# A change to a kernel

A Trainium2 kernel in raw Bass. Each change is traced through the code before it is run; then its result is given, and at the end why.

## The inputs

From the reference program:

~~~python
kernel_name = 'mk_gps_d1_gnn_r32_90b7ad'
~~~

The reference program's inputs, by name, type and shape:

~~~text
x: float32 [3125, 256]
src: int32 [50000]
dst: int32 [50000]
L0_gnn_W1: float32 [256, 512]
L0_gnn_b1: float32 [512]
L0_gnn_g1: float32 [512]
L0_gnn_bt1: float32 [512]
L0_gnn_W2: float32 [512, 256]
L0_gnn_b2: float32 [256]
L0_gnn_g2: float32 [256]
L0_gnn_bt2: float32 [256]
L0_gnn_eps_gin: float32 []
L0_mix_Wq: float32 [4, 256, 256]
L0_mix_Wk: float32 [4, 256, 256]
L0_mix_Wv: float32 [4, 256, 256]
L0_mix_Wo: float32 [4, 256, 256]
L0_mix_bo: float32 [4, 256]
L0_mix_ln1_g: float32 [4, 256]
L0_mix_ln1_b: float32 [4, 256]
L0_mix_W1: float32 [4, 256, 1024]
L0_mix_b1: float32 [4, 1024]
L0_mix_W2: float32 [4, 1024, 256]
L0_mix_b2: float32 [4, 256]
L0_mix_ln2_g: float32 [4, 256]
L0_mix_ln2_b: float32 [4, 256]
L0_ffn_router_w: float32 [8, 256]
L0_ffn_w1: float32 [8, 256, 256]
L0_ffn_b1: float32 [8, 256]
L0_ffn_w2: float32 [8, 256, 256]
L0_ffn_b2: float32 [8, 256]
~~~

## The kernel

This version passes the check below. Parts that the changes do not touch are left out, as marked.

~~~python
from contextlib import ExitStack
import concourse.bass as bass
from concourse import mybir
F32 = mybir.dt.float32
F16 = mybir.dt.float16
I32 = mybir.dt.int32
U32 = mybir.dt.uint32
ALU = mybir.AluOpType
ACT = mybir.ActivationFunctionType
AX = mybir.AxisListType.X
ds = bass.ds
N, D, L, E = 3125, 256, 4, 8
P = 128
TT = 125
TG = 5
GT = TT * TG
NG = N // GT
NT = N // TT
KC = D // P
FF = 4 * D
FC = FF // P
HEADS, DH = 8, 32
SCALE = DH ** -0.25
EPS = 1e-5
EDGES = 50000
ER = EDGES // TT
# ... lines 27 to 33 stand in the diff
GF = 2 * D
GC = GF // P
W_UP = 64.0
K_UP = 256.0
C_DOWN = 1.0 / (W_UP * K_UP)
PARTS = ((0, 375), (375, 250))
PAIRS = ((0, 250), (250, 250), (500, 125))
PASSES = ((0, 0), (0, 1), (1, 0))
QV0, K0, WO0, WA = 0, KC * 2 * D, KC * 3 * D, 2050
W10, W20, WB = 0, KC * FF, 4100
WAS, WBS = WA // NG, WB // NG
NPRM = 6 * KC + FC
MWC = 8195
MWS = MWC // NG
def build(nc, a):
    ctx = ExitStack()
    with ctx:
        def sb(name, shape, dt):
            return ctx.enter_context(nc.sbuf_tensor(name, shape, dt))
        def sem(name):
            return ctx.enter_context(nc.semaphore(name))
        X = sb("X", [TT, NT * D], F32)
        Z = sb("Z", [TT, (NT + 1) * D], F32)
        ft32 = sb("FT", [P, KC * N], F32)[:, :]
        FT = ft32.bitcast(F16).rearrange("p (s c n) -> p s c n", s=2, c=KC)
        KV = sb("KV", [P, 12800], F32)
        WAs = sb("WAs", [P, 2, WA], F16)
        wb32 = sb("WBs", [P, WB], F32)[:, :]
        hid32 = sb("HID", [P, FC * GT], F32)[:, :]
        WBs = wb32.bitcast(F16).rearrange("p (s n) -> p s n", s=2)
        HID = hid32.bitcast(F16).rearrange("p (s c n) -> p s c n", s=2, c=FC)
        H1 = sb("H1", [TT, TG, D], F32)
        QS = sb("QS", [TT, TG, D], F32)
        H2 = QS
        QN = sb("QN", [TT, TG, D], F32)
        STA = sb("STA", [P, WAS], F32)
        STB = sb("STB", [P, WBS], F32)
        BIAS = sb("BIAS", [2 * L, 2 * D], F16)
        SEL = sb("SEL", [2 * L, L, TT], F16)
        PRM = sb("PRM", [P, NPRM], F32)
        PR0 = sb("PR0", [P, 2 * KC], F32)
        IDF = sb("IDF", [P, P], F32)
        MASK = sb("MASK", [P, P], F32)
        EPSB = sb("EPSB", [TT, 2], F32)
        EXPO = sb("EXPO", [P, 8], F32)
        QMX = sb("QMX", [TT, TG, HEADS], F32)
        QSUM = sb("QSUM", [TT, TG, HEADS], F32)
        RINV = sb("RINV", [TT, TG, HEADS], F32)
        KMX = sb("KMX", [P, KC, 3], F32)
        KM = sb("KM", [P, KC], F32)
        NKB = sb("NKB", [P, KC], F32)
        KDIF = sb("KDIF", [P, KC], F32)
        FAC = sb("FAC", [P, KC], F32)
        KSG = sb("KSG", [P, KC, 3], F32)
        KS = sb("KS", [P, KC], F32)
        RKS = sb("RKS", [P, KC], F32)
        CTXA = hid32[:, 3500:3500 + KC * P].rearrange("p (c n) -> p c n", c=KC)
        CTXM = hid32[:, 3200:3200 + KC * P].rearrange("p (c n) -> p c n", c=KC)
        CTX = hid32[:, 4000:4000 + KC * P].bitcast(F16).rearrange("p (s c n) -> p s c n", s=2, c=KC)
        M = sb("M", [P, 2, KC, D], F16)
        V0 = 11400
        V = KV[:TT, V0:V0 + TG * D].bitcast(F16).rearrange("p (s n) -> p s n", s=2)
        KE = hid32[:, 0:KC * GT].rearrange("p (c n) -> p c n", c=KC)
        KT = hid32[:TT, KC * GT:KC * GT + 2 * TG * P].bitcast(F16).rearrange(
            "p (s m j c) -> p s m j c", s=2, m=KC, j=TG)
        XIN = QS
        DSTI, DSTF = KV[:TT, 0:ER].bitcast(I32), KV[:TT, ER:2 * ER]
        EDGI = hid32[:, 2750:2750 + NT + 1].bitcast(I32)
        EDGF = sb("EDGF", [P, NT + 1], F32)[:, :]
        JUNK = KV[:TT, 2 * ER:2 * ER + NT * ER // 2].bitcast(F16).rearrange("p (t n) -> p t n", t=NT)
        XNH = KV[:TT, 12800 - N // TT * D:12800].bitcast(F16)
        ONES = hid32[:, 2800:2800 + P]
        CNT = sb("CNT", [TT, NT + 1], F32)
        SEG = sb("SEG", [P, NT + 1], F32)
        SEGI = sb("SEGI", [P, NT + 1], I32)
        GRI = sb("GRI", [P, NT], I32)
        GRF = hid32[:, 2400:2400 + 5 * (NT + 1)].rearrange("p (k t) -> p k t", k=5)
        KIDI = sb("KIDI", [P, 2], I32)
# ... lines 112 to 157 left out
        class Unit:
            def __init__(self, k):
# ... lines 160 to 164 left out
                self.stats = sem(f"ln{k}_stats")
# ... lines 166 to 168 left out
                self.turned = sem(f"ln{k}_turned")
                self.hi = sem(f"ln{k}_hi")
                self.lo = sem(f"ln{k}_lo")
        UX, U1, U2, U3 = Unit("x"), Unit("1"), Unit("2"), Unit("3")
        names = """edge_consts dst_float list_step bn_step x_loaded xn_hl_hi xn_hl_lo xn_stored z_init ctx_scl fac ctx_turned k_sum consts consts0 prm0_loaded prm_loaded wa_loaded wa_used wa_split wb_loaded wb_used wb_split k_mm k_max v_hi q_max qv_mm qv_evac q_exp q_sum q_rinv q_norm q_turned q_hi q_lo ke ke_turned kt_hi kt_lo ctx_zero ctx_mm ctx_acc ctx_lo m_mm m_hi m_lo ao_mm ao_evac f1_mm g_hi g_lo f2_mm f2_evac eps_ready out_stored held dst_loaded cnt cnt_mm g_list list_ready consts1 bias_step oh_loc oh_done agg_mm agg_add gw_loaded zs z_turned zt t_mm t_evac t_stat bn_mv bn_b xhl_loaded xhl_used th_relu th_hi th_lo y_mm y_evac y_stat r_relu r_turned x1 x_in_loaded x_in_used x_plus mw_loaded mw_used mw_split rw_lo x_tok log_mm log rt comb cbg cb_turned ct cb_mm cb_add e1_mm eg_hi eg_lo e2_mm e_out""".split()
        S = {n: sem(n) for n in names}
# ... lines 175 to 177 left out
        def by_twos(engine, body):
            with engine.Fori(0, NG // 2) as i:
# ... lines 180 to 182 left out
        def hold(engine, semaphore, value):
            engine.wait_ge(semaphore, value)
            engine.sem_inc(S["held"], 1)
# ... lines 186 to 190 left out
        def _(sp):
            sp.dma_start(X[:, 0:TG * D].rearrange("p (j d) -> p j d", j=TG),
                         a["x"][0:GT, :].rearrange("(j p) d -> p j d", j=TG)).then_inc(S["x_loaded"], 16)
# ... lines 194 to 197 left out
            def load_x(g):
                sp.dma_start(X[:, ds(g * (TG * D), TG * D)].rearrange("p (j d) -> p j d", j=TG),
                             a["x"].rearrange("(g j p) d -> g p j d", g=NG, j=TG)[ds(g, 1)]
                             .rearrange("a p j d -> p (a j) d")).then_inc(S["x_loaded"], 16)
# ... lines 202 to 212 left out
            with sp.Fori(0, NG - 1) as g:
                sp.wait_ge(S["x_loaded"], 16 * g + 16)
                load_x(g + 1)
            with sp.Fori(0, NG - 1) as g:
# ... lines 217 to 228 left out
            with sp.Fori(0, L) as l:
                sp.wait_ge(U1.lo, 15 * l + 13)
# ... lines 231 to 238 left out
                with sp.Fori(1, NG) as g:
# ... lines 240 to 244 left out
                with sp.Fori(0, NG - 1) as g:
# ... lines 246 to 255 left out
            with sp.Fori(0, NG) as g:
# ... lines 257 to 267 left out
            with sp.Fori(0, NG) as g:
                sp.wait_ge(S["mw_used"], g + 1)
                sp.dma_start(STM, a["mw"][:, ds(g, 1), :].rearrange("p a c -> p (a c)")).then_inc(S["mw_loaded"], 16)
            with sp.Fori(0, NG) as g:
# ... lines 272 to 277 left out
        def _(pool):
# ... lines 279 to 282 left out
            def rstd(U, u):
                hold(pool, U.moments, (u + 1) * TG)
# ... lines 285 to 306 left out
            rstd(UX, 0)
# ... lines 308 to 312 left out
            hold(pool, S["consts1"], 1)
# ... lines 314 to 324 left out
            def split_a(i, g):
                hold(pool, S["wa_split"], 3 * i + 1)
# ... lines 327 to 330 left out
                hold(pool, S["wa_split"], 3 * i + 3)
                pool.sem_inc(S["wa_used"], 1)
            def split_b(i, g):
                hold(pool, S["wb_split"], 3 * i + 1)
# ... lines 335 to 338 left out
                hold(pool, S["wb_split"], 3 * i + 3)
                pool.sem_inc(S["wb_used"], 1)
            with pool.Fori(0, NG - 1) as g:
                rstd(UX, g + 1)
                rstd(U1, g)
                split_a(g, g)
            rstd(U1, NG - 1)
            split_a(NG - 1, NG - 1)
            def gathers(n, slots):
                for r in slots:
                    pool.wait_ge(idx_loaded[r], 16 * n + 16)
                    hold(pool, S["agg_mm"], n * RING + r + 1)
# ... lines 351 to 355 left out
            hold(pool, S["xn_stored"], 16 * NG)
            gathers(0, range(EXTRA))
            with pool.Fori(0, L) as l:
# ... lines 359 to 369 left out
                with pool.Fori(1, NG) as g:
# ... lines 371 to 373 left out
                gathers(l * NG, range(4, RING))
                with pool.Fori(0, NG - 1) as g:
                    n = l * NG + g
                    gathers(n + 1, range(0, 4))
                    rstd(U2, n + 1)
                    gathers(n + 1, range(4, RING))
                    rstd(U1, n + NG)
                    split_a(n + NG, g)
                split_a(l * NG + 2 * NG - 1, NG - 1)
                gathers(l * NG + NG, range(EXTRA))
                rstd(U1, l * NG + 2 * NG - 1)
            def bn_scales(i, chunks, g0, b0):
                pool.wait_ge(S["bn_mv"], (GC, GC + KC)[i])
                pool.tensor_scalar(BVE[:, 0, :chunks], BMV[:, :chunks, 1], 1.0, EPS, ALU.mult, ALU.add).then_inc(S["bn_step"], 1)
                pool.wait_ge(S["bn_step"], 4 * i + 1)
                pool.tensor_tensor(BVE[:, 1, :chunks], BVE[:, 0, :chunks], EXPO[:, :chunks], ALU.pow).then_inc(S["bn_step"], 1)
                pool.wait_ge(S["bn_step"], 4 * i + 2)
                pool.tensor_tensor(BVE[:, 2, :chunks], BVE[:, 1, :chunks], GPR[:, g0:g0 + chunks], ALU.mult).then_inc(S["bn_step"], 1)
                pool.wait_ge(S["bn_step"], 4 * i + 3)
                pool.tensor_tensor(BVE[:, 0, :chunks], BVE[:, 2, :chunks], BMV[:, :chunks, 0], ALU.mult).then_inc(S["bn_step"], 1)
                pool.wait_ge(S["bn_step"], 4 * i + 4)
                pool.tensor_tensor(BVE[:, 3, :chunks], GPR[:, b0:b0 + chunks], BVE[:, 0, :chunks], ALU.subtract).then_inc(S["bn_b"], 1)
            pool.wait_ge(S["gw_loaded"], 80)
            pool.tensor_scalar(RWF[:, 1, :], RWF[:, 0, :], W_UP, 0.0, ALU.mult, ALU.add).then_inc(S["rw_lo"], 1)
            pool.wait_ge(S["rw_lo"], 1)
            pool.tensor_copy(RW[:, 0, :], RWF[:, 1, :]).then_inc(S["rw_lo"], 1)
            pool.wait_ge(S["rw_lo"], 2)
            pool.tensor_tensor(RW[:, 1, :], RWF[:, 1, :], RW[:, 0, :], ALU.subtract).then_inc(S["rw_lo"], 1)
            hold(pool, U1.h, (L + 1) * NT)
            pool.sem_inc(S["x_in_used"], 1)
            with pool.Fori(0, NG) as g:
                xg = X[:, ds(g * TG * D, TG * D)].rearrange("p (j d) -> p j d", j=TG)
                pool.wait_ge(S["x_in_loaded"], 16 * g + 16)
                pool.tensor_tensor(xg, xg, XIN[:, :, :], ALU.add).then_inc(S["x_plus"], 1)
                hold(pool, S["x_plus"], g + 1)
                pool.sem_inc(S["x_in_used"], 1)
            bn_scales(0, GC, GC, 2 * GC)
            bn_scales(1, KC, 3 * GC + KC, 3 * GC + 2 * KC)
            def add_tokens(g):
                xg = X[:, ds(g * TG * D, TG * D)].rearrange("p (j d) -> p j d", j=TG)
                pool.wait_ge(U3.h, (g + 1) * TG)
                pool.tensor_tensor(xg, xg, H1[:, :, :], ALU.add).then_inc(S["x_tok"], 1)
            rstd(U3, 0)
            with pool.Fori(1, NG) as g:
                add_tokens(g - 1)
                rstd(U3, g)
            add_tokens(NG - 1)
        @block.tensor
        def _(pe):
            pe.sem_inc(S["q_turned"], 1)
            pe.sem_inc(S["ke_turned"], 2)
            pe.sem_inc(S["ctx_mm"], 2)
            for c in ("y_mm", "cb_mm"):
                pe.sem_inc(S[c], 1)
            pe.sem_inc(S["r_turned"], 1)
            pe.sem_inc(S["z_turned"], 1)
            pe.sem_inc(S["agg_mm"], RING)
            for U in (U1, U2, U3):
                pe.sem_inc(U.turned, 1)
            def turn(U, u, H, free, pairs=(0, 1, 2)):
                for i in pairs:
                    off, w = PAIRS[i]
                    pe.wait_ge(U.h, u * TG + (2 * i + 2 if i < 2 else TG))
                    if i in free:
                        pe.wait_ge(*free[i])
                    for t in range(w // TT):
                        for c in range(KC):
                            last = pe.transpose(PT[:, i % 2, c * 250 + t * TT:c * 250 + (t + 1) * TT],
                                                H[:, 2 * i + t, c * P:(c + 1) * P], IDF[:TT, :TT])
                    last.then_inc(U.turned, 1)
            def mm3(out, lhs, rhs, chunks, more=False):
                for k in range(chunks):
                    for s, (x, y) in enumerate(PASSES):
                        last = pe.matmul(out, lhs(x, k), rhs(y, k), start=(k == 0 and s == 0),
                                         stop=(not more and k == chunks - 1 and s == len(PASSES) - 1))
                return last
            pe.wait_ge(S["consts"], 10)
            turn(U1, 0, H1, {2: (U1.lo, 2)})
            pe.wait_ge(S["cnt"], NT - 1)
            pe.matmul(TM[:, 0, 0:NT + 1], ONES[:TT], CNT[:, :], start=True, stop=True).then_inc(S["cnt_mm"], 1)
            turn(U1, 1, H1, {0: (U1.lo, 4), 2: (U1.lo, 5)})
            pe.wait_ge(S["g_list"], 6)
            pe.matmul(TM[:, 1, :], ONES, DIAG.rearrange("p w h n -> p (w h n)"), start=True, stop=True).then_inc(S["cnt_mm"], 1)
            pe.wait_ge(S["list_ready"], 3)
            with pe.Fori(2, NG - 1) as g:
                turn(U1, g, H1, {0: (U1.lo, g * 3 + 1), 2: (U1.lo, g * 3 + 2)})
            def bias(out, l, w):
                return pe.matmul(out, SEL[:, ds(l, 1), :].rearrange("p a c -> p (a c)"), BIAS[:, w * D:(w + 1) * D],
                                 start=False, stop=True)
            def k_product(l, g, n):
                pe.wait_ge(U1.lo, 3 * n + 4)
                pe.wait_ge(S["kt_lo"], KC * n + KC)
                for m in range(KC):
                    for p, (off, w) in enumerate(PARTS):
                        mm3(FFP[:, 2 * m + p, :w],
                            lambda x, k: WAs[:, x, K0 + k * D + m * P:K0 + k * D + (m + 1) * P],
                            lambda y, k: ft(y, k, g * GT + off, w), KC).then_inc(S["k_mm"], 1)
            def qv_product(l, g, n, tiles=range(TG)):
                for j in tiles:
                    if j != 1:
                        pe.wait_ge(S["qv_evac"], n * TG + 1 + (j - 1 if j else 0))
                    mm3(TM[:TT, j % 2, :], lambda x, k: ft(x, k, g * GT + j * TT, TT),
                        lambda y, k: WAs[:, y, QV0 + k * 2 * D:QV0 + (k + 1) * 2 * D], KC).then_inc(S["qv_mm"], 1)
            def turn_q(n, pairs=(0, 1, 2)):
                for i in pairs:
                    off, w = PAIRS[i]
                    pe.wait_ge(S["q_norm"], n * TG + (2 * i + 2 if i < 2 else TG) + 1)
                    if i != 1:
                        pe.wait_ge(S["q_lo"], n * 3 + 1 + (1 if i else 0))
                    for t in range(w // TT):
                        for c in range(KC):
                            last = pe.transpose(PT[:, i % 2, c * 250 + t * TT:c * 250 + (t + 1) * TT],
                                                QN[:, 2 * i + t, c * P:(c + 1) * P], IDF[:TT, :TT])
                    last.then_inc(S["q_turned"], 1)
            def attention_out(l, g, n, first, second):
                for j in range(TG):
                    if j == 0:
                        pe.wait_ge(*first)
                        pe.wait_ge(S["q_lo"], 3 * n + 4)
                    if j == 1:
                        pe.wait_ge(*second)
                    if j > 1:
                        pe.wait_ge(S["ao_evac"], n * TG + j)
                    mm3(TM[:TT, j % 2, :D], lambda x, k: ft(x, k, g * GT + j * TT, TT),
                        lambda y, k: M[:, y, k, :], KC, more=True)
                    bias(TM[:TT, j % 2, :D], l, 0).then_inc(S["ao_mm"], 1)
            def aggregate(n, u, free):
                pe.wait_ge(S["oh_done"], n * RING + u + 1)
                pe.wait_ge(*free)
                pe.wait_ge(gathered[u], 16 * EC * n + 16 * EC)
                for c in range(EC):
                    for s in range(2):
                        last = pe.matmul(TM[:TT, u % 2, :D], OH[:, u, c, :], GAT[:, u, c, s * D:(s + 1) * D],
                                         start=(c == 0 and s == 0), stop=(c == EC - 1 and s == 1))
                last.then_inc(S["agg_mm"], 1)
            def ff1(l, g, n, free):
                pe.wait_ge(U2.lo, 3 * n + 4)
                for m in range(FC):
                    if m >= 2:
                        pe.wait_ge(S["g_lo"], 16 * n + 2 * m - 2 + 1)
                    for p, (off, w) in enumerate(PARTS):
                        mm3(FFP[:, 2 * (m % 2) + p, :w],
                            lambda x, k: WBs[:, x, W10 + k * FF + m * P:W10 + k * FF + (m + 1) * P],
                            lambda y, k: ft(y, k, g * GT + off, w), KC).then_inc(S["f1_mm"], 1)
                    u = m - 1
                    if 0 <= u < RING:
                        aggregate(n, u, free if u < 2 else (S["agg_add"], n * RING + u))
            def ff2(l, n, j, free=None):
                if free is not None:
                    pe.wait_ge(*free)
                if j == 0:
                    pe.wait_ge(S["g_lo"], 16 * n + 17)
                elif j > 1:
                    pe.wait_ge(S["f2_evac"], n * TG + j)
                mm3(TM[:TT, j % 2, :D], lambda x, k: HID[:, x, k, j * TT:(j + 1) * TT],
                    lambda y, k: WBs[:, y, W20 + k * D:W20 + (k + 1) * D], FC, more=True)
                bias(TM[:TT, j % 2, :D], l, 1).then_inc(S["f2_mm"], 1)
            def step(l, g, n, free, before, after):
                ff1(l, g, n, free)
                banks = [(S["agg_add"], (n + 1) * RING), (S["agg_add"], (n + 1) * RING + 1)]
                if before:
                    turn(U1, n + NG - 1, H1, {0: (U2.lo, 3 * n + 4), 2: (U1.lo, 3 * (n + NG - 1) + 2)}, (0, 1))
                if after:
                    attention_out(l, g + 1, n + 1, *banks)
                    banks = [(S["ao_evac"], (n + 2) * TG + 1), None]
                if before:
                    turn(U1, n + NG - 1, H1, {2: (U1.lo, 3 * (n + NG - 1) + 2)}, (2,))
# ... lines 541 to 543 left out
                if after:
                    turn(U2, n + 1, H2, {0: (U1.lo, 3 * (n + NG) + 1), 2: (U2.lo, 3 * (n + 1) + 2)}, (0, 1))
                ff2(l, n, 3)
                if after:
                    turn(U2, n + 1, H2, {0: (U1.lo, 3 * (n + NG) + 1), 2: (U2.lo, 3 * (n + 1) + 2)}, (2,))
                ff2(l, n, 4)
            with pe.Fori(0, L) as l:
# ... lines 551 to 557 left out
                def context(n):
                    pe.wait_ge(U1.lo, 3 * (l * NG + NG) + 1)
# ... lines 560 to 572 left out
                turn(U1, u4, H1, {0: (U2.lo, 3 * l * NG + 1)}, (0, 1))
                turn_k(l * NG, 0)
                qv_product(l, 0, l * NG, (2,))
                turn(U1, u4, H1, {2: (U1.lo, 3 * u4 + 2)}, (2,))
                turn_k(l * NG, 1)
                qv_product(l, 0, l * NG, (3, 4))
                with pe.Fori(1, NG) as g:
# ... lines 580 to 606 left out
                turn(U2, n0, H2, {0: (U1.lo, 3 * (n0 + NG) + 1), 2: (U2.lo, 3 * n0 + 2)})
                step(l, 0, n0, (S["ao_evac"], (n0 + 1) * TG + 1), False, True)
                with pe.Fori(1, NG - 1) as g:
# ... lines 610 to 614 left out
            def turn_z(g):
                for i, (off, w) in enumerate(PAIRS):
                    pe.wait_ge(S["zs"], g + 1)
                    pe.wait_ge(S["zt"], 3 * g + 1 + (1 if i == 2 else 0))
                    for t in range(w // TT):
                        for c in range(KC):
                            last = pe.transpose(PT[:, i % 2, c * 250 + t * TT:c * 250 + (t + 1) * TT],
                                                H1[:, 2 * i + t, c * P:(c + 1) * P], IDF[:TT, :TT])
# ... lines 623 to 669 left out
            def logits(g):
                pe.wait_ge(U3.lo, 3 * g + 4)
# ... lines 672 to 680 left out
            for g in range(NG):
                free = {0: (U3.lo, 3 * g + 1), 2: (U3.lo, 3 * g + 2)}
                turn(U3, g, H1, free, (0, 1))
                if g + 2 < NG:
                    turn_r(g + 2, g % 2)
                turn(U3, g, H1, free, (2,))
# ... lines 687 to 725 left out
            def expert_group(g, last):
# ... lines 727 to 734 left out
                with pe.Fori(1, E // 2 - 1) as h:
# ... lines 736 to 746 left out
            with pe.Fori(0, NG - 1) as g:
# ... lines 748 to 750 left out
        def _(act):
# ... lines 752 to 756 left out
            def ln_hi(U, u, g, scale, bias, pairs=(0, 1, 2)):
                for i in pairs:
                    off, w = PAIRS[i]
                    act.wait_ge(U.turned, 3 * u + i + 2)
# ... lines 761 to 769 left out
            def rows_of_xn(g):
                for j in range(TG):
                    act.wait_ge(UX.h, g * TG + j + 1)
# ... lines 773 to 783 left out
            count_edges(range(1, NA))
            rows_of_xn(1)
            split_hi_a(1, 1)
            ln_hi(U1, 0, 0, PR0[:, 0:KC], PR0[:, KC:2 * KC])
            count_edges(range(NA, NT))
            with act.Fori(2, NG) as g:
                rows_of_xn(g)
                split_hi_a(g, g)
                ln_hi(U1, g - 1, g - 1, PR0[:, 0:KC], PR0[:, KC:2 * KC])
# ... lines 793 to 799 left out
            def phase_a(l, g, n, with_q):
# ... lines 801 to 822 left out
                def early(pairs):
                    if with_q:
                        q_hi(g - 1, n - 1, pairs)
                    else:
                        ln_hi(U1, n + NG - 1, NG - 1, PRM[:, 16:18], PRM[:, 18:20], pairs)
# ... lines 828 to 846 left out
                hold(act, S["f2_evac"], l * NG * TG + 1)
# ... lines 848 to 857 left out
            hold(act, S["xn_stored"], 16 * NG)
            with act.Fori(0, L) as l:
                n0 = l * NG
                phase_a(l, 0, n0, False)
                with act.Fori(1, NG) as g:
# ... lines 863 to 865 left out
                hold(act, S["m_mm"], l + 1)
# ... lines 867 to 873 left out
                with act.Fori(1, NG - 1) as g:
                    n = l * NG + g
                    gelu(n)
                    ln_hi(U1, n + NG - 1, g - 1, PRM[:, 0:2], PRM[:, 2:4])
# ... lines 878 to 880 left out
                ln_hi(U1, n0 + 2 * NG - 2, NG - 2, PRM[:, 0:2], PRM[:, 2:4])
# ... lines 882 to 907 left out
            def gnn2(g, u, last):
                if not last:
                    relu_hi(g + 1, 1 - u)
                for m in range(KC):
                    for p, (off, w) in enumerate(PARTS):
                        hold(act, S["y_mm"], 4 * g + 2 * m + p + 2)
# ... lines 914 to 917 left out
            hold(act, S["bn_b"], 1)
# ... lines 919 to 921 left out
            hold(act, S["th_lo"], NG * GC)
# ... lines 923 to 926 left out
            def mw_hi(g):
                hold(act, S["mw_loaded"], 16 * g + 16)
                act.activation(MW[:, 0, ds(g * MWS, MWS)], STM, ACT.Copy, scale=W_UP).then_inc(S["mw_split"], 1)
            def tokens_hi(g):
                for i, (off, w) in enumerate(PAIRS):
                    act.wait_ge(U3.turned, 3 * g + i + 2)
                    act.activation(FT[:, 0, :, ds(g * GT + off, w)],
                                   PT[:, i % 2, 0:500].rearrange("p (c w) -> p c w", c=KC)[:, :, :w],
                                   ACT.Copy).then_inc(U3.hi, 1)
            relu_out(0, 0)
            relu_out(1, 1)
            mw_hi(0)
            hold(act, S["r_turned"], TG + 1)
            relu_out(2, 0)
            for g in range(NG):
                tokens_hi(g)
                if g + 3 < NG:
                    hold(act, S["r_turned"], (g + 2) * TG + 1)
                    relu_out(g + 3, (g + 1) % 2)
                if g + 1 < NG:
                    mw_hi(g + 1)
            act.wait_ge(S["rt"], 2)
            act.activation(RT[:, 1, :, :], RT[:, 0, :, :], ACT.Exp).then_inc(S["rt"], 1)
            def combine_up(g):
                act.wait_ge(S["cb_turned"], g + 1)
                act.wait_ge(S["cb_mm"], g * TG + 1)
                act.activation(CT[:, 0:4 * TT], PT[:E, 0, 0:4 * TT], ACT.Copy).then_inc(S["ct"], 1)
                act.activation(CT[:, 4 * TT:GT], PT[:E, 1, 0:TT], ACT.Copy).then_inc(S["ct"], 1)
            def expert_gelu(g, e, q):
                x = g * E + e
                for m in range(KC):
                    for p, (off, w) in enumerate(PARTS):
                        ps = FFP[:, 2 * m + p, :w]
                        hold(act, S["e1_mm"], 4 * x + 2 * m + p + 1)
                        act.activation(HID[:, 0, 2 * q + m, off:off + w], ps, ACT.Gelu,
                                       bias=EB1[:, ds(e * KC + m, 1)], scale=1 / W_UP).then_inc(S["eg_hi"], 1)
                        act.activation(ps, ps, ACT.Gelu, bias=EB1[:, ds(e * KC + m, 1)],
                                       scale=1 / W_UP).then_inc(S["eg_hi"], 1)
            def expert_group(g, last):
                with act.Fori(0, E // 2 - 1) as h:
                    expert_gelu(g, h * 2 + 1, 1)
                    expert_gelu(g, h * 2 + 2, 0)
                if not last:
                    combine_up(g + 1)
                expert_gelu(g, E - 1, 1)
                if not last:
                    expert_gelu(g + 1, 0, 0)
            expert_gelu(0, 0, 0)
            combine_up(0)
            with act.Fori(0, NG - 1) as g:
                expert_group(g, False)
            expert_group(NG - 1, True)
        @block.vector
        def _(v):
            for s, c in (("qv_evac", 1), ("q_lo", 1), ("kt_lo", 2), ("ctx_acc", 2), ("ao_evac", 1),
                         ("f2_evac", 1), ("g_lo", 1)):
                v.sem_inc(S[s], c)
            v.sem_inc(U1.lo, 1)
            v.sem_inc(U2.lo, 1)
            v.sem_inc(U3.lo, 1)
            v.sem_inc(S["oh_loc"], RING)
            v.sem_inc(S["agg_add"], 1)
            v.sem_inc(S["k_sum"], 1)
            for c in ("x1", "log", "cb_add", "e_out", "mw_used"):
                v.sem_inc(S[c], 1)
            v.sem_inc(S["eg_lo"], 4)
            def stats(U, u, src):
                for j in range(TG):
                    v.bn_stats(U.ST[:, j, :], src(j)).then_inc(U.stats, 1)
                hold(v, U.stats, u * TG + TG)
                for j in range(TG):
                    v.bn_aggr(U.MV[:, j, :], U.ST[:, j, :]).then_inc(U.moments, 1)
            def norm(U, u, src, dst):
                v.wait_ge(U.scales, 3 * u + 3)
                for j in range(TG):
                    v.tensor_scalar(dst(j), src(j), U.RS[:, j:j + 1], U.MR[:, j:j + 1], ALU.mult,
                                    ALU.subtract).then_inc(U.h, 1)
            def ln_lo(U, u, g, pairs=(0, 1, 2)):
                for i in pairs:
                    off, w = PAIRS[i]
                    v.wait_ge(U.hi, 12 * u + 4 * (i + 1))
                    v.tensor_tensor(FT[:, 1, :, ds(g * GT + off, w)],
# ... lines 1009 to 1022 stand in the diff
                    v.wait_ge(S["xn_hl_hi"], g * TG + j + 1)
# ... lines 1024 to 1038 stand in the diff
            v.tensor_copy(SEG[:, :], SEGI[:, :]).then_inc(S["list_step"], 1)
            v.wait_ge(S["list_step"], 2)
            v.tensor_tensor(GRF[:, 0, 0:NT], SEG[:, 1:NT + 1], SEG[:, 0:NT], ALU.subtract).then_inc(S["list_step"], 1)
            v.wait_ge(S["list_step"], 3)
            v.tensor_scalar(GRI[:, :], GRF[:, 0, 0:NT], 1 / EG, (EG - 1) / (2 * EG), ALU.mult, ALU.add).then_inc(S["list_step"], 1)
            v.wait_ge(S["list_step"], 4)
            v.tensor_copy(GRF[:, 1, 0:NT], GRI[:, :]).then_inc(S["list_step"], 1)
            v.memset(GRF[:, 4, :], 1.0).then_inc(S["list_step"], 1)
            v.memset(GRF[:, 3, 0:1], 0.0).then_inc(S["list_step"], 1)
            v.wait_ge(S["list_step"], 7)
            v.tensor_tensor_scan(GRF[:, 2, 0:NT], GRF[:, 4, 0:NT], GRF[:, 1, 0:NT], 0.0, ALU.mult, ALU.add)\
                .then_inc(S["list_step"], 1)
            v.wait_ge(S["list_step"], 8)
            v.scalar_tensor_tensor(GRF[:, 3, 1:NT + 1], GRF[:, 2, 0:NT], -float(EG), SEG[:, 1:NT + 1], ALU.mult, ALU.add)\
                .then_inc(S["list_step"], 1)
            v.wait_ge(S["list_step"], 9)
            v.tensor_tensor(GRF[:, 0, 0:NT], GRF[:, 3, 1:NT + 1], GRF[:, 3, 0:NT], ALU.subtract).then_inc(S["list_step"], 1)
            v.wait_ge(S["consts"], 10)
            v.tensor_scalar(KIDX[:, 1, :], KIDX[:, 0, :], float(EG), None, ALU.mult).then_inc(S["list_step"], 1)
            v.wait_ge(S["list_step"], 10)
            for h in range(2):
                v.tensor_scalar(GMK[:, h, 0, :], GRF[:, 2, 0:NT], KIDX[:, 0, h:h + 1], None, ALU.is_le).then_inc(S["list_step"], 1)
                v.wait_ge(S["list_step"], 11 + 2 * h + 1)
                v.tensor_tensor(GMK[:, h, 1, :], GMK[:, h, 0, :], GRF[:, 0, 0:NT], ALU.mult).then_inc(S["list_step"], 1)
            v.wait_ge(S["list_step"], 15)
            for h in range(2):
                v.tensor_reduce(LSF[:, h, 1:2], GMK[:, h, 0, :], AX, ALU.add).then_inc(S["list_step"], 1)
                v.tensor_reduce(LSF[:, h, 0:1], GMK[:, h, 1, :], AX, ALU.add).then_inc(S["list_step"], 1)
            v.wait_ge(S["list_step"], 19)
            v.tensor_tensor(KIDX[:, 0, :], LSF[:, :, 0], KIDX[:, 1, :], ALU.add).then_inc(S["list_step"], 1)
            v.wait_ge(S["list_step"], 20)
            v.tensor_scalar(LSF[:, :, 0], KIDX[:, 0, :], float(EDGES), None, ALU.min).then_inc(S["g_list"], 1)
            v.wait_ge(S["cnt"], NT - 1)
            v.wait_ge(S["g_list"], 1)
            for w in range(2):
                for h in range(2):
                    v.tensor_scalar(DIAG[:, w, h, :], IDF[:, :], LSF[:, h, w:w + 1], None, ALU.mult).then_inc(S["g_list"], 1)
            v.wait_ge(S["prm0_loaded"], 48)
            v.tensor_scalar(BSF[:, 0:D], BSF[:, 0:D], W_UP, None, ALU.mult).then_inc(S["bias_step"], 1)
            v.tensor_reduce(EVEN[:, 0:1], IDF[:2 * L, 0:2 * L].rearrange("p (l w) -> p w l", w=2)[:, 0, :], AX, ALU.add).then_inc(S["bias_step"], 1)
            v.tensor_reduce(EVEN[:, 1:2], IDF[:2 * L, 0:2 * L].rearrange("p (l w) -> p w l", w=2)[:, 1, :], AX, ALU.add).then_inc(S["bias_step"], 1)
            v.wait_ge(S["bias_step"], 3)
            v.tensor_copy(BSH, BSF).then_inc(S["bias_step"], 1)
            v.wait_ge(S["bias_step"], 4)
            v.tensor_tensor(BSR, BSF, BSH, ALU.subtract).then_inc(S["bias_step"], 1)
            v.wait_ge(S["bias_step"], 5)
            v.tensor_scalar(BSR, BSR, EVEN[:, 1:2], None, ALU.mult).then_inc(S["bias_step"], 1)
            v.wait_ge(S["bias_step"], 6)
            v.scalar_tensor_tensor(BIAS[:, :], BSH, EVEN[:, 0:1], BSR, ALU.mult, ALU.add).then_inc(S["g_list"], 1)
            v.wait_ge(S["cnt_mm"], 2)
            v.tensor_copy(LROW[0:1, :], TM[0:1, 1, :]).then_inc(S["list_ready"], 1)
# ... lines 1090 to 1100 stand in the diff
                v.tensor_scalar(LOC[:, u, :], IDXR[:, u, :].rearrange("p (c w) -> p w c", w=2)[:, 1, :],
                                TBF[:, ds(n * RING + u, 1)], None, ALU.subtract).then_inc(S["oh_loc"], 1)
                v.wait_ge(S["agg_mm"], n * RING + u + 1)
                v.wait_ge(S["oh_loc"], (n + 1) * RING + u + 1)
                for c in range(EC):
                    last = v.tensor_scalar(OH[:, u, c, :], IOTA[:, :], LOC[:, u, c:c + 1], None, ALU.is_equal)
                last.then_inc(S["oh_done"], 1)
            def sums(n, u):
                tile = v.value_load(LROW[0:1, ds(256 + (n * RING + u), 1)], min_val=0, max_val=NT)
                z = Z[:, ds(tile * D, D)]
                v.wait_ge(S["agg_mm"], (n + 1) * RING + u + 1)
                v.wait_ge(S["agg_add"], n * RING + u + 1)
                v.tensor_tensor(z, TM[:TT, u % 2, :D], z, ALU.add).then_inc(S["agg_add"], 1)
            def q_lo(g, n, pairs=(0, 1, 2)):
                for i in pairs:
                    off, w = PAIRS[i]
                    v.wait_ge(S["q_hi"], 3 * n + i + 1)
                    v.scalar_tensor_tensor(FT[:, 1, :, ds(g * GT + off, w)],
                                           PT[:, i % 2, 0:500].rearrange("p (c w) -> p c w", c=KC)[:, :, :w], W_UP,
                                           FT[:, 0, :, ds(g * GT + off, w)], ALU.mult, ALU.subtract)\
                        .then_inc(S["q_lo"], 1)
            def kt_lo(n, m):
                v.wait_ge(S["kt_hi"], KC * n + m + 1)
                v.scalar_tensor_tensor(KT[:, 1, m, :, :], KTP[m], K_UP, KT[:, 0, m, :, :], ALU.mult, ALU.subtract)\
                    .then_inc(S["kt_lo"], 1)
            def ctx_add(n):
                for m in range(KC):
                    v.wait_ge(S["ctx_mm"], KC * n + m + 3)
                    v.wait_ge(S["ctx_scl"], KC * n + m + 1)
                    v.tensor_tensor(CTXA[:, m, :], PT[:, m, :P], CTXA[:, m, :], ALU.add).then_inc(S["ctx_acc"], 1)
            def phase_a(l, g, n, with_q):
                for m in range(KC):
                    for p, (off, w) in enumerate(PARTS):
                        v.wait_ge(S["k_mm"], 4 * n + 2 * m + p + 1)
                        v.tensor_reduce(KMX[:, m, p:p + 1], FFP[:, 2 * m + p, :w], AX, ALU.max).then_inc(S["k_max"], 1)
                v.wait_ge(S["ctx_zero"], 3 * l + 3)
                v.wait_ge(S["k_max"], 8 * n + 4)
                v.tensor_reduce(KM[:, :], KMX[:, :, :], AX, ALU.max).then_inc(S["k_max"], 1)
                v.wait_ge(S["k_max"], 8 * n + 5)
                v.tensor_tensor(KDIF[:, :], KMX[:, :, 2], KM[:, :], ALU.subtract).then_inc(S["k_max"], 1)
                v.tensor_scalar(NKB[:, :], KM[:, :], -SCALE / W_UP, None, ALU.mult).then_inc(S["k_max"], 1)
                v.wait_ge(S["k_max"], 8 * n + 6)
                v.tensor_copy(KMX[:, :, 2], KM[:, :]).then_inc(S["k_max"], 1)
                if with_q:
                    ctx_add(n - 1)
                v.wait_ge(S["fac"], n + 1)
                for m in range(KC):
                    v.wait_ge(S["ctx_acc"], KC * n + m + 1)
                    v.tensor_scalar(CTXA[:, m, :], CTXA[:, m, :], FAC[:, m:m + 1], None, ALU.mult).then_inc(S["ctx_scl"], 1)
                v.wait_ge(S["k_sum"], 2 * n + 1)
                v.tensor_tensor(KSG[:, :, 2], KS[:, :], FAC[:, :], ALU.mult).then_inc(S["k_sum"], 1)
                def qv(j):
                    if j == 0:
                        v.wait_ge(S["q_norm"], n * TG + 1)
                    q = TM[:TT, j % 2, 0:D].rearrange("p (h c) -> p h c", h=HEADS)
                    v.wait_ge(S["v_hi"], n * TG + j + 1)
                    v.tensor_reduce(QMX[:, j, :], q, AX, ALU.max).then_inc(S["q_max"], 1)
                    v.tensor_tensor(V[:, 1, j * D:(j + 1) * D], TM[:TT, j % 2, D:2 * D], V[:, 0, j * D:(j + 1) * D],
                                    ALU.subtract)
                    v.wait_ge(S["q_max"], n * TG + j + 1)
                    v.tensor_tensor(QS[:, j, :].rearrange("p (h c) -> p h c", h=HEADS), q,
                                    QMX[:, j, :].unsqueeze(2).to_broadcast([TT, HEADS, DH]), ALU.subtract)\
                        .then_inc(S["qv_evac"], 1)
                def q_sum(i):
                    j0, j1 = ((0, 3), (3, TG))[i]
                    v.wait_ge(S["q_exp"], n * TG + j1)
                    v.tensor_reduce(QSUM[:, j0:j1, :].rearrange("p j h -> p (j h)"),
                                    QS[:, j0:j1, :].rearrange("p j (h c) -> p (j h) c", h=HEADS),
                                    AX, ALU.add).then_inc(S["q_sum"], 1)
                    v.wait_ge(S["q_sum"], 2 * n + i + 1)
                    v.reciprocal(RINV[:, j0:j1, :], QSUM[:, j0:j1, :]).then_inc(S["q_rinv"], 1)
                def early(pairs):
                    if with_q:
                        q_lo(g - 1, n - 1, pairs)
                    else:
                        ln_lo(U1, n + NG - 1, NG - 1, pairs)
                qv(0)
                if with_q:
# ... lines 1179 to 1201 left out
            def tile_stats(U, u, g, evac, n, j):
                hold(v, evac, n * TG + j + 2)
                v.bn_stats(U.ST[:, j, :], X[:, ds(g * (TG * D) + j * D, D)]).then_inc(U.stats, 1)
            def moments(U, u):
                hold(v, U.stats, u * TG + TG)
                for j in range(TG):
                    v.bn_aggr(U.MV[:, j, :], U.ST[:, j, :]).then_inc(U.moments, 1)
            def normalise(U, u, g, H):
                v.wait_ge(U.turned, 3 * u + 1)
                norm(U, u, lambda j: X[:, ds(g * (TG * D) + j * D, D)], lambda j: H[:, j, :])
# ... lines 1212 to 1216 left out
            def step(g, n, before, after, first=False):
# ... lines 1218 to 1220 left out
                st1 = lambda j: tile_stats(U1, n + NG, g, S["f2_evac"], n, j)
                lo1 = lambda i: ln_lo(U1, n + NG - 1, g - 1, (i,)) if before else None
                lo2 = lambda i: ln_lo(U2, n + 1, g + 1, (i,)) if after else None
                for m in range(FC):
                    gelu_lo(n, m)
                    if m == 0 and before:
                        normalise(U1, n + NG - 1, g - 1, H1)
# ... lines 1228 to 1231 left out
                    if 3 <= m <= 5 and after:
                        one_hot(n + 1, m - 3)
                if after:
# ... lines 1235 to 1252 left out
                if after:
# ... lines 1254 to 1257 left out
                if after:
# ... lines 1259 to 1263 left out
                if after:
# ... lines 1265 to 1271 left out
                moments(U1, n + NG)
            for u in range(EXTRA):
                one_hot(0, u)
            with v.Fori(0, L) as l:
# ... lines 1276 to 1280 left out
                with v.Fori(1, NG) as g:
# ... lines 1282 to 1305 left out
                ln_lo(U2, n0, 0)
                step(0, n0, False, True, True)
                with v.Fori(1, NG - 1) as g:
# ... lines 1309 to 1313 left out
                normalise(U1, n4 + NG, NG - 1, H1)
            v.wait_ge(U1.h, (L + 1) * NT)
            hold(v, S["agg_add"], L * NG * RING + 1)
            def z_copy(g):
                v.wait_ge(S["z_turned"], 3 * g + 1)
                v.tensor_copy(H1[:, :, :], Z[:, ds(g * (TG * D), TG * D)].rearrange("p (j d) -> p j d", j=TG)).then_inc(S["zs"], 1)
            def gnn1(g, u, last):
                if not last:
                    z_copy(g + 1)
                for m in range(GC):
                    for p, (off, w) in enumerate(PARTS):
                        hold(v, S["t_evac"], 8 * g + 2 * m + p + 5)
# ... lines 1326 to 1332 left out
            def gnn2(g, u, last):
                if not last:
                    th_lo(g + 1, 1 - u)
                for m in range(KC):
                    for p, (off, w) in enumerate(PARTS):
                        hold(v, S["y_evac"], 4 * g + 2 * m + p + 5)
# ... lines 1339 to 1343 left out
            hold(v, S["agg_add"], UNITS + 1)
# ... lines 1345 to 1348 left out
            hold(v, S["bn_b"], 1)
# ... lines 1350 to 1355 left out
            hold(v, S["bn_mv"], GC + KC)
# ... lines 1357 to 1361 left out
            def tokens_lo(g, pairs):
                for i in pairs:
                    off, w = PAIRS[i]
                    v.wait_ge(U3.hi, 3 * g + i + 1)
                    v.tensor_tensor(FT[:, 1, :, ds(g * GT + off, w)],
                                    PT[:, i % 2, 0:500].rearrange("p (c w) -> p c w", c=KC)[:, :, :w],
                                    FT[:, 0, :, ds(g * GT + off, w)], ALU.subtract).then_inc(U3.lo, 1)
# ... lines 1369 to 1376 left out
            def last_norm(g, before, following, after_that):
                v.wait_ge(U3.turned, 3 * g + 1)
                v.wait_ge(S["x_tok"], g + 1)
                norm(U3, g, tile_of(g), lambda j: H1[:, j, :])
                if following:
                    hold(v, S["x1"], (g + 2) * TG + 1)
                    stats(U3, g + 1, tile_of(g + 1))
# ... lines 1384 to 1386 left out
                if before:
# ... lines 1388 to 1393 left out
            hold(v, S["x1"], TG + 1)
            stats(U3, 0, tile_of(0))
# ... lines 1396 to 1398 left out
            with v.Fori(1, NG - 2) as g:
# ... lines 1400 to 1447 left out
            hold(v, S["comb"], 1)
# ... lines 1449 to 1464 left out
            def expert_step(g, e, following, q):
                lo = lambda m, p: expert_lo(*following, q, m, p) if following else None
                lo(0, 0)
                expert_out(g, e, 0)
                lo(0, 1)
                expert_out(g, e, 1)
                expert_out(g, e, 2)
                lo(1, 0)
                lo(1, 1)
# ... lines 1474 to 1482 left out
            def expert_group(g, last):
# ... lines 1484 to 1494 left out
                with v.Fori(1, E // 2 - 1) as h:
# ... lines 1496 to 1505 left out
            with v.Fori(0, NG - 1) as g:
# ... lines 1507 to 1554 left out
~~~

## The check

Each version is built for the chip and then run in the instruction-level simulator with its race detector on. The run must end, and the outputs must be finite and agree with the reference within bounds. A version can fail by a data race, a semaphore race, a deadlock, NaN or inf, wrong values, a read of memory that it has not written, or a refusal by the build. The simulator fills memory that was never written with NaN and refuses most reads of bytes that still belong to an earlier tile. The race detector takes semaphore waits and drains, with what follows from them, as order. Queue order serves between TensorE's matmuls and transposes, except in the row-tile case below; on another engine it does not order a compute instruction's write after an earlier compute instruction's read, whatever the distance. It also counts as data races, when nothing orders them, two engines on one PSUM bank and 32-partition quadrant, reads included; two matmuls from different row tiles of one tiling mode into one bank and quadrant; and two Pool instructions in which different Q7 cores both read or both write the same 16 partitions, the cores being counted from each operand's start partition. A wait on an engine's compute instruction covers its earlier compute instructions. Most reads of SBUF or PSUM bytes last written under another tensor's name are refused, padding included.

## Change 1, to the kernel above

~~~diff
--- before.py
+++ after.py
@@ -27,7 +27,7 @@
 EC = 4
 EG = EC * P
 UNITS = EDGES // EG + NT
-NA = 14
+NA = 8
 RING = 6
 EXTRA = UNITS - L * NG * RING
 assert 0 < EXTRA <= 2
@@ -1009,14 +1009,15 @@
                                     PT[:, i % 2, 0:500].rearrange("p (c w) -> p c w", c=KC)[:, :, :w],
                                     FT[:, 0, :, ds(g * GT + off, w)], ALU.subtract).then_inc(U.lo, 1)
             tile_of = lambda g: lambda j: X[:, ds(g * (TG * D) + j * D, D)]
-            def first_norms(g, before, after):
+            def norm_x(g):
                 norm(UX, g, tile_of(g), tile_of(g))
-                if after:
-                    hold(v, S["x_loaded"], 16 * g + 32)
-                    stats(UX, g + 1, tile_of(g + 1))
-                if before:
-                    v.wait_ge(U1.turned, 3 * (g - 1) + 1)
-                    norm(U1, g - 1, tile_of(g - 1), lambda j: H1[:, j, :])
+            def stats_x(g):
+                hold(v, S["x_loaded"], 16 * g + 16)
+                stats(UX, g, tile_of(g))
+            def norm_1(g):
+                v.wait_ge(U1.turned, 3 * g + 1)
+                norm(U1, g, tile_of(g), lambda j: H1[:, j, :])
+            def stats_1(g):
                 hold(v, UX.h, (g + 1) * TG)
                 stats(U1, g, tile_of(g))
                 for j in range(TG):
@@ -1024,15 +1025,28 @@
                     last = v.tensor_tensor(XNH[:, ds(g * (TG * 2 * D) + (j * 2 * D + D), D)], tile_of(g)(j),
                                            XNH[:, ds(g * (TG * 2 * D) + j * 2 * D, D)], ALU.subtract)
                 last.then_inc(S["xn_hl_lo"], 1)
-                if before:
-                    ln_lo(U1, g - 1, g - 1)
-            hold(v, S["x_loaded"], 16)
-            stats(UX, 0, tile_of(0))
+            def first_norms(g, load=True, more=True):
+                ln_lo(U1, g - 1, g - 1, (0,))
+                if more:
+                    norm_x(g + 1)
+                ln_lo(U1, g - 1, g - 1, (1,))
+                if load:
+                    stats_x(g + 2)
+                ln_lo(U1, g - 1, g - 1, (2,))
+                norm_1(g)
+                if more:
+                    stats_1(g + 1)
+            stats_x(0)
             v.wait_ge(S["dst_loaded"], 16)
             v.tensor_copy(DSTF, DSTI).then_inc(S["dst_float"], 1)
-            first_norms(0, False, True)
-            with v.Fori(1, 3) as g:
-                first_norms(g, True, True)
+            norm_x(0)
+            stats_x(1)
+            stats_1(0)
+            norm_x(1)
+            stats_x(2)
+            norm_1(0)
+            stats_1(1)
+            first_norms(1)
             v.wait_ge(S["cnt_mm"], 1)
             v.tensor_scalar(SEGI[:, :], TM[:, 0, 0:NT + 1], 0.5, EDGES / 2, ALU.mult, ALU.add).then_inc(S["list_step"], 1)
             v.wait_ge(S["list_step"], 1)
@@ -1090,11 +1104,10 @@
             v.tensor_scalar(TBF[:, :], TM[:, 1, 256:512], float(TT), None, ALU.mult).then_inc(S["list_ready"], 1)
             hold(v, S["list_ready"], 2)
             v.sem_inc(S["list_ready"], 1)
-            with v.Fori(3, NG - 1) as g:
-                first_norms(g, True, True)
-            first_norms(NG - 1, True, False)
-            v.wait_ge(U1.turned, 3 * (NG - 1) + 1)
-            norm(U1, NG - 1, tile_of(NG - 1), lambda j: H1[:, j, :])
+            with v.Fori(2, NG - 2) as g:
+                first_norms(g)
+            first_norms(NG - 2, False)
+            first_norms(NG - 1, False, False)
             hold(v, S["z_init"], NT)
             def one_hot(n, u):
                 hold(v, idx_loaded[u], 16 * n + 16)
~~~

### Trace

1. The hunks, in order.
 - Constants: `NA` goes from 14 to 8. It sets where `count_edges(range(1, NA))` ends and `count_edges(range(NA, NT))` starts on the Scalar engine.
 - Vector helpers: `first_norms` is split into `norm_x`, `stats_x`, `norm_1`, `stats_1`. These touch X, H1, XNH, `UX`/`U1` ST, MV, RS, MR, and the semaphores `x_loaded`, `UX.h`, `U1.turned`, `xn_hl_lo`.
 - New `first_norms(g)`: `ln_lo(U1, g - 1, ...)` by pairs, interleaved with `norm_x(g + 1)` and `stats_x(g + 2)`, then `norm_1(g)` and `stats_1(g + 1)`. It touches PT banks 0 and 1, FT and `U1.lo`.
 - Prologue before the list code: nine calls from `stats_x(0)` to `stats_1(1)` with the `dst_float` copy among them, then `first_norms(1)`.
 - After the list code: `Fori(2, NG - 2)`, then `first_norms(NG - 2, False)` and `first_norms(NG - 1, False, False)`.

2. Constants by hand: GT = 625, NG = 5, NT = 25. `Fori(2, 3)` runs g = 2 only. The Vector order becomes:
 - Prologue: SX0, NX0, SX1, S10, NX1, SX2, N10, S11.
 - `first_norms(1)`: lo(0) pair 0, NX2, lo(0) pair 1, SX3, lo(0) pair 2, N11, S12.
 - The list code.
 - g = 2: lo(1), NX3, SX4, N12, S13.
 - g = 3: lo(2), NX4, N13, S14.
 - g = 4: lo(3), N14.
 Every unit occurs once: UX 0..4, U1 stats 0..4, U1 norm 0..4, lo 0..3. The set of work equals the old one.

3. Are the x loads waited for? `stats_x(g)` holds `x_loaded` at 16g+16, which is 16 for g = 0, 32 for g = 1 and 80 for g = 4. SP starts load g+1 only after `x_loaded` reaches 16g+16, so only one load is in flight and a partial count cannot satisfy a later wait. This is closed by `sp.wait_ge(S["x_loaded"], 16 * g + 16)`.

4. Are ST and MV overwritten too early? `stats_x(2)` follows `norm_x(1)`, whose `v.wait_ge(U.scales, 3 * u + 3)` is 6. Pool gets there after `hold(pool, U.moments, 10)`, so the `bn_aggr` reads of ST have completed. Some inner lines of `rstd` are left out, but its final scales count is what every norm relies on. U1 is alike: S11 follows N10 and S12 follows N11. RS and MR are rewritten by Pool only after `moments` of the next unit, which comes from a Vector instruction later than the norm that reads them; a wait on that instruction covers the earlier ones.

5. Does `norm_1(g)` read X after its in-place write has landed? N11 reads X group 1. S11 earlier did `hold(v, UX.h, (g + 1) * TG)` with value 10, after NX1. N10 has S10's hold at 5. Closed.

6. Is H1 overwritten while TensorE reads it? N11 waits for `U1.turned` >= 4. The semaphore starts at 1 and `turn(U1, 0)` adds 3. Pair 2 of that turn waits for `(U1.lo, 2)`, and `U1.lo` is 2 after lo(0) pair 0, which precedes N11. This can be met and is ordered.

7. Does lo(0) depend on something later on Vector? It waits for `U1.hi` 4, 8 and 12 from Scalar's `ln_hi(U1, 0, ...)`, which stands after `rows_of_xn(1)` and `split_hi_a(1, 1)`. `rows_of_xn(1)` needs `UX.h` up to 10, given by NX1, already issued. Pool's `rstd(UX, 1)`, `rstd(U1, 0)` and `split_a(0, 0)` need SX1 and S10, also earlier. The body of `split_hi_a` is left out; nothing printed makes it wait for later Vector work. S12 then needs `xn_hl_hi` up to 15 from `rows_of_xn(2)`, which follows `count_edges(range(8, 25))` on Scalar and needs NX2. NX2 was issued before S12. Vector therefore reaches the list code.

8. NA: both ranges still cover 1..24 once. The counting output JUNK is KV columns 800 to 5800, and XNH starts at 12800 - 6400 = 6400, so moving `rows_of_xn(1)` ahead of six more counts makes no overlap. The body of `count_edges` is left out.

9. List code, first wait: `v.wait_ge(S["cnt_mm"], 1)`. TensorE runs `turn(U1, 0, ...)`, whose pair 2 has `U1.lo` 2. It then waits for `cnt` 24, which the Scalar counts are to supply, and issues the first matmul. Both are reachable, so `cnt_mm` = 1 and Vector goes on.

10. List code, second wait: does anything between the two waits on TensorE need Vector work that has now moved? TensorE after the first matmul:
 `turn(U1, 1, H1, {0: (U1.lo, 4), 2: (U1.lo, 5)})`
 `pe.wait_ge(S["g_list"], 6)`
 `pe.matmul(TM[:, 1, :], ONES, DIAG...).then_inc(S["cnt_mm"], 1)`.
 The matmul stands after all three pairs of the turn, on one in-order queue.

11. Count `U1.lo`. It starts at 1 from `v.sem_inc(U1.lo, 1)`, and each pair of `ln_lo` adds 1 by `.then_inc(U.lo, 1)`. Before the list code the new program has run only `ln_lo(U1, 0, 0, ...)` for pairs 0, 1 and 2. The value is 4.
 - Pair 0 of turn 1: `U1.h` >= 7 (N11 makes it 10) and `lo` >= 4, met.
 - Pair 1: `U1.h` >= 9, met.
 - Pair 2: `U1.h` >= 10, met; `U1.lo` >= 5, not met.
 The fifth count is pair 0 of `ln_lo(U1, 1, 1, ...)`, now the first call of `first_norms(2)`.

12. Where does `first_norms(2)` stand? After the list code, in `with v.Fori(2, NG - 2)`. The list code contains `v.wait_ge(S["cnt_mm"], 2)` before `v.tensor_copy(LROW[0:1, :], TM[0:1, 1, :])`. Vector does the five `g_list` group-one steps and the bias steps, then stops there with `cnt_mm` = 1. TensorE stops at `U1.lo` >= 5 with 4. Each waits for the other.

13. Can another increment release either side? The printed increments of `cnt_mm` are the two matmuls, and those of `U1.lo` are the initial one and `ln_lo`, whose pair order is Vector's own. Scalar's `ln_hi(U1, 1, ...)` can turn pair 0 into `U1.hi` 16, but the consumer of that is the unreached `ln_lo`. In the old order `first_norms(2)` ran `ln_lo(U1, 1, 1)` before the list code, taking `U1.lo` to 7, so the same TensorE wait was satisfied. The moved call is the one that broke it.

14. Other places after the stall: the last trips have their waits in order. N14 waits for `turned` 13, from turn 3, whose pair 2 needs `lo` >= 11; after lo(3) the value is 13. PT reuse in the interleaved `ln_lo` is guarded by `lo` for pairs 0 and 2. No printed access before the stall is unordered.

15. Weighing: the cycle of steps 10 to 12 does not depend on timing, because both counts are fixed by program order. No race was found in the printed lines that precede it. The forecast is a hang between Vector at `cnt_mm` >= 2 and TensorE at `U1.lo` >= 5.

Verdict before the run: it deadlocks (chance of passing: 2 in 100).

### Result

The version deadlocked.

~~~text
DeadlockException: Deadlock detected!
simulate(): machine quiescent with 15 timeline(s) still parked — deadlock:
  Core 0: DVE waits for PE, PE waits for DVE.
  The program has branches, so an instruction said to be still to come may never run.
  Core 0: DVE is stuck at I-7650 (TensorCopy, kernel.py:1103): cnt_mm (Sem187) is 1 and must be >= 2. PE I-1338 (Matmult, kernel.py:456) would add 1, but comes 2 instructions after I-1335, where PE is stuck.
  Core 0: PE is stuck at I-1335 (Matmult, kernel.py:441): ln1_lo (Sem113) is 4 and must be >= 5. DVE I-7661 (TensorTensor, kernel.py:1008) would add 1, but comes 6 instructions after I-7650, where DVE is stuck; 17 more instructions would add to it.
  Core 0: PL is stuck at I-661 (EventSemaphore, just before kernel.py:285): lnx_moments (Sem101) is 20 and must be >= 25. DVE I-7679 (BNStatsAggregate, kernel.py:998) would add 1, but comes 20 instructions after I-7650, where DVE is stuck; 4 more instructions would add to it.
  Core 0: SP is stuck at I-11685 (Fus
~~~

## Trying a fix

Steps 10 to 12 found it: DVE I-7650 needs `cnt_mm` 2 while it is 1; PE I-1335 needs `ln1_lo` 5 while it is 4. The repair must let TensorE issue the second list matmul before pair 2, keeping the earlier list code. The message is cut at SP.

~~~diff
--- before.py
+++ after.py
@@ -452,7 +452,8 @@
             pe.wait_ge(S["cnt"], NT - 1)
             pe.matmul(TM[:, 0, 0:NT + 1], ONES[:TT], CNT[:, :], start=True, stop=True).then_inc(S["cnt_mm"], 1)
-            turn(U1, 1, H1, {0: (U1.lo, 4), 2: (U1.lo, 5)})
+            turn(U1, 1, H1, {0: (U1.lo, 4)}, (0, 1))
             pe.wait_ge(S["g_list"], 6)
             pe.matmul(TM[:, 1, :], ONES, DIAG.rearrange("p w h n -> p (w h n)"), start=True, stop=True).then_inc(S["cnt_mm"], 1)
+            turn(U1, 1, H1, {2: (U1.lo, 5)}, (2,))
             pe.wait_ge(S["list_ready"], 3)
             with pe.Fori(2, NG - 1) as g:
~~~

Pairs 0 and 1 need only `U1.lo` 4, and `g_list` 6 needs no later turn, so `cnt_mm` reaches 2. Vector then runs `ln_lo(U1, 1, 1, (0,))`, whose `U1.turned` 5 exists, and frees pair 2 at 5. All totals stay the same, and PT bank 0 keeps its guard. The later trips count through by hand. Left-out lines and interleavings hidden by the early stall remain the risk, a modest one. Chance of passing: 87 in 100.

The patched version passed the check.

The pass confirms that the list exchange now ends and that the later trips, unreached before, are ordered in the simulator; the patch was not run on a chip. It cures the fault. No overlap goes, since pair 2's fifth `U1.lo` count comes only after the list code. The cause's "must" is too strong: pair 0 of `ln_lo(U1, 1, 1)` ahead of that code would likely serve too. The forecast's "whose `U1.turned` 5 exists" belongs to Scalar's `ln_hi`; `ln_lo` waits for `U1.hi` 16.

## Why change 1 failed

A wait can be met only by increments that do not themselves stand behind it. The rule comes from the code: each engine's program is followed in order, and no other printed increment meets either wait. Before the change, `first_norms(2)` ran `ln_lo(U1, 1, 1)` ahead of the list code and took the count to 7. The Trainium skill's page on debugging hangs lists unsatisfiable semaphore waits as a cause, so a chip would hang as well (not run).

The trace in hindsight. The forecast of a deadlock was right, and steps 10 to 12 decided it. Step 7 rested on the left-out body of `split_hi_a`, step 8 on that of `count_edges`, and step 4 partly on left-out lines of `rstd`. The failing run settles the doubts that bear on reaching the stall: both engines got there, so the `cnt` wait for 24 was met and unit 0 was split. The Pool report of `lnx_moments` at 20 agrees with `stats_x(3)` done and `stats_x(4)` not reached. Step 14's reading of the last trips lies past the stall in that run; the patched version, which leaves the Vector order alone, ran them in the simulator.

To carry over. When one engine's stages are reordered around a one-off exchange with another engine, recount each semaphore at that exchange: every wait the other engine meets before its reply must be met by increments, from whichever engine, that do not themselves depend on that reply.
